# A change to a kernel

A Trainium2 kernel in raw Bass. Each change is traced through the code before it is run; then its result is given, and at the end why.

## The kernel

This version passes the check below. Parts that the changes do not touch are left out, as marked.

~~~python
from contextlib import ExitStack
import numpy as np
import concourse.bass as bass
from concourse import mybir
ALU = mybir.AluOpType
ACT = mybir.ActivationFunctionType
AX = mybir.AxisListType
F32 = mybir.dt.float32
F16 = mybir.dt.float16
BF16 = mybir.dt.bfloat16
P = 128
S = 100
E = 512
KC = E // P
H = 16
D = 128
HG = 4
NHG = H // HG
GB = 5
X_SCALE = 16.0
W_SCALE = 64.0
V_SCALE = 8.0
F = 1408
FC = F // P
NE = 8
R = 16
L = 128
CD = E // H
CV_SCALE = 32.0
H_SCALE = 8.0
LORA = 2.0
MEM = 53200
def tiles_of(nb):
    n = -(-nb * S // P)
    assert nb * S % n == 0
    return n, nb * S // n
class Tile:
    def __init__(self, count, hg, t, tm, ahead):
        self.count, self.hg, self.t, self.tm, self.ahead = count, hg, t, tm, ahead
        self.cols = slice(t * tm, (t + 1) * tm)
def first_tiles(nb, count, ahead):
    nt, tm = tiles_of(nb)
    return [Tile(count + t, 0, t, tm, ahead) for t in range(nt)]
def attention_plan(nb, nxt):
    nt, tm = tiles_of(nb)
    steps = NHG * nb
    proj, turn, wo = ([[] for _ in range(steps)] for _ in range(3))
    for hg in range(NHG):
        if hg + 1 < NHG:
            tiles = [Tile((hg + 1) * nt + t, hg + 1, t, tm, False) for t in range(nt)]
        else:
            tiles = first_tiles(nxt, NHG * nt, True) if nxt else []
        for tile in tiles:
            at = hg * nb + (tile.t if nb > nt else 0)
            proj[at].append(tile)
            turn[at + (nb > nt)].append(tile)
        for t in range(nt):
            last = -(-(t + 1) * tm // S) - 1
            wo[min(hg * nb + last + 1, steps - 1)].append(hg * nt + t)
    return proj, turn, wo
def decoder_layer(nc, x, wq, wk, wv, wo, q_scale, k_scale, ctxT_in, cwq, cwkv_in, cwo, wg, wu, wd,
                  ag, au, ad, bg, bu, bd, wr, x1, out):
    NB = x.shape[0] // S
    FULL, REST = NB // GB, NB % GB
    NT, TM = tiles_of(GB)
    GS = GB * S
    with ExitStack() as ctx:
        def sb(name, shape, dt):
            return ctx.enter_context(nc.sbuf_tensor(name, shape, dt))
        def sem(name):
            return ctx.enter_context(nc.semaphore(name))
        mem = sb("mem", [P, MEM], F32)
        class Cut:
            def __init__(self, at):
                self.at = at
            def __call__(self, shape, dt=F32):
                n = int(np.prod(shape))
                words = n if dt == F32 else (n + 1) // 2
                ap = mem[:, self.at:self.at + words]
                self.at += words
                assert self.at <= MEM, self.at
                if dt != F32:
                    ap = ap.bitcast(dt)
                names = "abcd"[:len(shape)]
                sizes = {k: v for k, v in zip(names, shape)}
                return ap.rearrange(f"p ({' '.join(names)}) -> p {' '.join(names)}", **sizes)
        cut = Cut(0)
# ... lines 88 to 97 left out
        wo_lo = cut([H, E], F16)
        xin = cut([NT, E])
        xres = cut([NT, E])
        xT_hi = cut([KC, GS], F16)
        xT_lo = cut([KC, GS], F16)
        xTn_hi = cut([KC, GS], F16)
        xTn_lo = cut([KC, GS], F16)
        stage_a = Cut(cut.at)([2, KC, 512])
        qkT = cut([2, HG, GS + 12])[:, :, :, 0:GS]
        oT_hi = cut([HG, GS], F16)
        oT_lo = cut([HG, GS], F16)
        v = cut([2, HG * D])
        qk = cut([2, 2 * HG, D])
# ... lines 111 to 123 left out
        cut = Cut(phase_start)
# ... lines 125 to 138 left out
        y = cut([NT, E])
        yT_hi, yT_lo = cut([KC, GS], F16), cut([KC, GS], F16)
        part_start = cut.at
        stage_b = Cut(part_start)([2, 2048])
        yn = cut([NT, E])
        shared_end = cut.at
        qpT = cut([KC, GS])
        ckT = cut([KC, GS])
        ctxT = cut([GS])
        cv = cut([GB, E])
        cprobs = cut([4, HG, S])
        cpT = cut([2, HG, S])
        cmx = cut([4, HG])
        cden = cut([2, H])
        crden = cut([2, H])
        on = cut([E])
        coT_hi, coT_lo = cut([KC, GS], F16), cut([KC, GS], F16)
        cut = Cut(shared_end)
        spread = yn[:, :, :].rearrange("p t (k e r) -> p t k e r", k=4, e=NE)
        rt = {n: cut([NT, NE]) for n in ("l", "p", "a", "b")}
        col = {n: cut([NT]) for n in ("m", "d", "r", "w1", "w2")}
        sel = cut([4, NT, NE])
        msk = cut([4, GS])
        tmp = cut([4, GS])
        am_hi, am_lo = cut([4, GS], F16), cut([4, GS], F16)
        hb_hi, hb_lo = cut([FC, GS], F16), cut([FC, GS], F16)
        gb = cut([GS])
        ub = cut([GS])
        gate = cut([3, GS])
        up = cut([2, GS])
        hh = cut([3, GS])
        hs_hi, hs_lo = cut([2, GS], F16), cut([2, GS], F16)
        d_hi, d_lo = cut([GS], F16), cut([GS], F16)
        ps = ctx.enter_context(nc.psum_tensor("ps", [P, 8, 512], F32))
        ps_qk, ps_T = ps[:, 0:2, :], ps[:, 2:4, :]
        ps_vw, ps_s, ps_pT, ps_o = (ps[:, b, :] for b in range(4, 8))
        names = ("ident0 ident half scales wld0 wld1 whi wlo qkl qks "
                 "xin xres bst mv var rstd xn lnT xhi xlo "
                 "xTc qkp raw sq ss ms rr qkn qkT qTe kTe vp ve s mx sub exp den rden norm pTp pTe "
                 "o ohi olo w add x1")
        s = {n: sem("s_" + n) for n in names.split()}
        names = ("wld0 wld1 whi wlo wkv mask rank y ctx out bst mv var rstd yn lnT lnhi lnlo "
                 "qp qpe ck cke v ve sc mx sub exp den rden pT pTe pv on oT ohi olo w x2 "
                 "rl lg top rexp chain spread mT mTe a am ahi alo base gb sg0 ub lora gs us sgs "
                 "h hhi hlo ad dt dsum dhi dlo yp add")
        c = {n: sem("c_" + n) for n in names.split()}
        block = ctx.enter_context(nc.Block())
        N_STEP, N_QK = NHG * GB, NHG * NT
        STATS_AT, NORM_AT, TURN_AT = N_STEP - 11, N_STEP - 10, (N_STEP - 8, N_STEP - 7)
        def turned_at(n, nxt):
            return [t for t in range(tiles_of(nxt)[0]) if n == TURN_AT[t // 2]] if nxt else []
        def self_attention(eng, group):
            with eng.Fori(0, FULL - 1) as g:
                group(g, GB, GB)
            group(FULL - 1, GB, REST)
            if REST:
                group(FULL, REST, 0)
        w_src = [w.rearrange("(c p) n -> p c n", p=P) for w in (wq, wk, wv)]
        wo_src = wo.rearrange("(h d) n -> d h n", d=D)
        PIECES = [(m, hg) for hg in range(NHG) for m in range(4)]
        B_PIECES = []
        def flat(ap):
            return ap if len(ap.shape) == 2 else ap.rearrange("p a b -> p (a b)")
        def add_pieces(hi, lo, src, chunks, width):
            step = max(1, 2048 // width)
            src = src.rearrange("(c p) n -> p c n", p=P)
            for a in range(0, chunks, step):
                b = min(chunks, a + step)
                B_PIECES.append((flat(hi)[:, a * width:b * width], flat(lo)[:, a * width:b * width],
                                 src[:, a:b, :], (b - a), width))
        add_pieces(cwq_hi, cwq_lo, cwq, KC, E)
        add_pieces(cwo_hi, cwo_lo, cwo, KC, E)
        add_pieces(wr_hi, wr_lo, wr, KC, NE)
        add_pieces(ag_hi, ag_lo, ag, KC, P)
        add_pieces(au_hi, au_lo, au, KC, P)
        add_pieces(wg_hi, wg_lo, wg, KC, F)
        add_pieces(wu_hi, wu_lo, wu, KC, F)
        add_pieces(bg_hi, bg_lo, bg, 1, F)
        add_pieces(bu_hi, bu_lo, bu, 1, F)
        add_pieces(ad_hi, ad_lo, ad, FC, P)
        add_pieces(wd_hi, wd_lo, wd, FC, E)
        add_pieces(bd_hi, bd_lo, bd, 1, E)
        GROUPS = FULL + (REST > 0)
        N_ALL_QK = FULL * NHG * NT + (NHG * tiles_of(REST)[0] if REST else 0)
        LINKS = 18
        def piece(m, hg, hi):
            if m < 3:
                return (wqkv_hi if hi else wqkv_lo)[:, :, m, hg * 512:(hg + 1) * 512]
            return (wo_hi if hi else wo_lo)[:, hg * HG:(hg + 1) * HG, :]
        @block.sync
        def _(sp):
            sp.dma_start(qks[:, 0:1], q_scale).then_inc(s["scales"], 16)
            sp.dma_start(qks[:, 1:2], k_scale).then_inc(s["scales"], 16)
            def rows_of(dram, t0, nb):
                nt, tm = tiles_of(nb)
                return dram[bass.ds(t0, nt * tm), :].rearrange("(t p) e -> p t e", p=tm)
            def load(buffer, dram, t0, nb, signal):
                nt, tm = tiles_of(nb)
                sp.dma_start(buffer[0:tm, 0:nt, :], rows_of(dram, t0, nb)).then_inc(s[signal], 16)
            def group(g, nb, nxt):
                nt, tm = tiles_of(nb)
                t0 = sp.snap(g * GS) if nxt == GB else g * GS
                load(xres, x, t0, nb, "xres")
                if nxt:
                    sp.wait_ge(s["lnT"], g * NT + nt)
                    load(xin, x[GS:, :], t0, nxt, "xin")
                sp.wait_ge(s["add"], g * N_QK + NHG * nt)
                sp.dma_start(rows_of(x1, t0, nb), xres[0:tm, 0:nt, :]).then_inc(s["x1"], 16)
                sp.wait_ge(s["x1"], g * 16 + 16)
            load(xin, x, 0, GB, "xin")
            for n, (m, hg) in enumerate(PIECES):
                if n >= 2:
                    sp.wait_ge(s["wlo"], n - 1)
                src = (w_src[m][:, :, hg * 512:(hg + 1) * 512] if m < 3
                       else wo_src[:, hg * HG:(hg + 1) * HG, :])
                sp.dma_start(stage_a[:, n % 2, :, :], src).then_inc(s[f"wld{n % 2}"], 16)
            self_attention(sp, group)
            sp.dma_start(cwkv[:, :], cwkv_in).then_inc(c["wkv"], 16)
            for n, (_, _, src, chunks, width) in enumerate(B_PIECES):
                if n >= 2:
                    sp.wait_ge(c["wlo"], n - 1)
                sp.dma_start(stage_b[:, n % 2, 0:chunks * width].rearrange(
                    "p (c n) -> p c n", c=chunks), src).then_inc(c[f"wld{n % 2}"], 16)
            def layer(g, nb):
                nt, tm = tiles_of(nb)
                t0 = sp.snap(g * GS) if nb == GB else g * GS
                b0 = sp.snap(g * GB) if nb == GB else g * GB
                src = x1[bass.ds(t0, nt * tm), :].rearrange("(t p) e -> p t e", p=tm)
                dst = out[bass.ds(t0, nt * tm), :].rearrange("(t p) e -> p t e", p=tm)
                keys = ctxT_in[bass.ds(b0, nb), :, 0:S].rearrange("b l k -> l b k")
                sp.wait_ge(c["out"], g * 16)
                sp.dma_start(y[0:tm, 0:nt, :], src).then_inc(c["y"], 16)
                sp.dma_start(ctxT[:, 0:nb * S].rearrange("l (b k) -> l b k", b=nb),
                             keys).then_inc(c["ctx"], 16)
                sp.wait_ge(c["add"], g * NT + nt)
                sp.dma_start(dst, y[0:tm, 0:nt, :]).then_inc(c["out"], 16)
            sp.wait_ge(c["wlo"], len(B_PIECES))
            with sp.Fori(0, FULL) as g:
                layer(g, GB)
            if REST:
                layer(FULL, REST)
            sp.wait_ge(c["out"], 16 * GROUPS)
        @block.gpsimd
        def _(pool):
            pool.memset(half[:, :], -0.5).then_inc(s["half"], 1)
            pool.memset(ident[:, :], 0.0).then_inc(s["ident0"], 1)
            pool.wait_ge(s["ident0"], 1)
            pool.affine_select(out=ident[:, :], in_=ident[:, :], compare_op=ALU.not_equal, fill=1.0,
                               base=0, pattern=[[-1, P]], channel_multiplier=1).then_inc(s["ident"], 1)
            pool.wait_ge(s["half"], 1)
            pool.memset(ident16[:, :], 0.0).then_inc(c["mask"], 1)
            pool.memset(mask[:, :, :], 0.0).then_inc(c["mask"], 1)
            pool.wait_ge(c["mask"], 2)
            pool.affine_select(out=ident16[:, :], in_=ident16[:, :], compare_op=ALU.not_equal,
                               fill=1.0, base=0, pattern=[[-1, P]],
                               channel_multiplier=1).then_inc(c["mask"], 1)
            pool.affine_select(out=mask[0:S, :, :], in_=mask[0:S, :, :], compare_op=ALU.is_ge,
                               fill=-1e30, base=0, pattern=[[0, HG], [-1, S]],
                               channel_multiplier=1).then_inc(c["mask"], 1)
            for e in range(NE):
                pool.memset(rank[:, :, e:e + 1], float(NE - e)).then_inc(c["rank"], 1)
            def ln_power(g, nb):
                nt, tm = tiles_of(nb)
                pool.wait_ge(s["var"], g + 1)
                pool.tensor_tensor(rstd[0:tm, 0:nt], var[0:tm, 0:nt], half[0:tm, 0:nt],
                                   ALU.pow).then_inc(s["rstd"], 1)
            def rms_power(b_qk, tile):
                i, tm = tile.count % 2, tile.tm
                pool.wait_ge(s["ms"], b_qk + tile.count + 1)
                pool.tensor_tensor(rr[0:tm, i, :], ms[0:tm, i, :], half[0:tm, 0:2 * HG],
                                   ALU.pow).then_inc(s["rr"], 1)
            def norm(b_step, n):
                pool.wait_ge(s["rden"], b_step + n + 1)
                pool.tensor_tensor(probs[0:S, n % 2, :, :], probs[0:S, n % 2, :, :],
                                   rden[0:S, :].unsqueeze(2).to_broadcast([S, HG, S]),
                                   ALU.mult).then_inc(s["norm"], 1)
            def group(g, nb, nxt):
                proj, _, _ = attention_plan(nb, nxt)
                b_step, b_qk, steps = g * N_STEP, g * N_QK, NHG * nb
                for n in range(steps):
                    for tile in (proj[n - 1] if n else []):
                        if nb > tiles_of(nb)[0]:
                            rms_power(b_qk, tile)
                    if n + 1 < steps or nxt:
                        norm(b_step, n + 1)
                    if nb == tiles_of(nb)[0]:
                        for tile in proj[n]:
                            rms_power(b_qk, tile)
                    if nxt and n == STATS_AT:
                        ln_power(g + 1, nxt)
            ln_power(0, GB)
            for tile in first_tiles(GB, 0, True):
                rms_power(0, tile)
            norm(0, 0)
            self_attention(pool, group)
            def layer(g, nb):
                nt, tm = tiles_of(nb)
                gs = nb * S
                for k in range(2):
                    pool.wait_ge(c["var"], g * 2 + k + 1)
                    pool.tensor_tensor(stats[3][0:tm, 0:nt], stats[2][0:tm, 0:nt], half[0:tm, 0:nt],
                                       ALU.pow).then_inc(c["rstd"], 1)
                for j in range(FC):
                    if j == 0:
                        pool.wait_ge(c["hlo"], g * 3 * FC)
                    for i in range(3):
                        if i == 0:
                            pool.wait_ge(c["sg0"], g * FC + j + 1)
                            pool.wait_ge(c["ub"], g * FC + j + 1)
                        else:
                            pool.wait_ge(c["sgs"], g * 2 * FC + 2 * j + i)
                            pool.wait_ge(c["us"], g * 2 * FC + 2 * j + i)
                        if j:
                            pool.wait_ge(c["hlo"], g * 3 * FC + 3 * (j - 1) + i + 1)
                        pool.tensor_tensor(hh[:, i, 0:gs], gate[:, i, 0:gs],
                                           ub[:, 0:gs] if i == 0 else up[:, i - 1, 0:gs],
                                           ALU.mult).then_inc(c["h"], 1)
            with pool.Fori(0, FULL) as g:
# ... lines 357 to 360 left out
        def _(act):
# ... lines 362 to 365 left out
            def rows_hi(b_t, t, tm):
                act.wait_ge(s["lnT"], b_t + t + 1)
                act.activation(xTn_hi[:, :, t * tm:(t + 1) * tm],
                               ps_T[:, t % 2, 0:KC * tm].rearrange("p (c t) -> p c t", c=KC),
                               ACT.Copy).then_inc(s["xhi"], 1)
            def take_raw(b_qk, tile):
                u, tm = tile.count, tile.tm
                src = ps_qk[0:tm, :, :].rearrange("p a (h d) -> p (a h) d", d=D)
                act.wait_ge(s["qkp"], b_qk + u + 1)
                if u:
                    act.wait_ge(s["ss"], b_qk + u)
                act.activation(sq[0:tm, :, :], src, ACT.Square).then_inc(s["sq"], 1)
                if u >= 2:
                    act.wait_ge(s["qkT"], b_qk + u - 1)
                act.activation(qk[0:tm, u % 2, :, :], src, ACT.Copy).then_inc(s["raw"], 1)
            def take_qT(b_qk, tile):
                act.wait_ge(s["qkT"], b_qk + tile.count + 1)
                act.activation(qkT[:, 0, :, tile.cols],
                               ps_T[:, 0, 0:HG * tile.tm].rearrange("p (h t) -> p h t", h=HG),
                               ACT.Copy, scale=qks[:, 2:3]).then_inc(s["qTe"], 1)
            def exponentials(b_step, n):
                act.wait_ge(s["sub"], b_step + n + 1)
                act.activation(probs[0:S, n % 2, :, :], probs[0:S, n % 2, :, :],
                               ACT.Exp).then_inc(s["exp"], 1)
            def take_v(b_step, n):
                act.wait_ge(s["vp"], b_step + n + 1)
                if n >= 2:
                    act.wait_ge(s["o"], b_step + n - 1)
                act.activation(v[0:S, n % 2, :], ps_vw[0:S, :], ACT.Copy,
                               scale=V_SCALE / (X_SCALE * W_SCALE)).then_inc(s["ve"], 1)
            def group(g, nb, nxt):
                proj, turn, _ = attention_plan(nb, nxt)
                b_step, b_qk, steps = g * N_STEP, g * N_QK, NHG * nb
                for n in range(steps):
                    b = n % nb
                    act.wait_ge(s["pTp"], b_step + n + 1)
                    if n:
                        act.wait_ge(s["o"], b_step + n)
                    act.activation(pT[0:S, :, :], ps_pT[0:S, 0:HG * S].rearrange(
                        "p (h t) -> p h t", h=HG), ACT.Copy).then_inc(s["pTe"], 1)
                    if n + 1 < steps or nxt:
                        exponentials(b_step, n + 1)
                        take_v(b_step, n + 1)
                    act.wait_ge(s["o"], b_step + n + 1)
                    act.activation(oT_hi[:, :, b * S:(b + 1) * S],
                                   ps_o[:, 0:HG * S].rearrange("p (h t) -> p h t", h=HG),
                                   ACT.Copy).then_inc(s["ohi"], 1)
                    for tile in proj[n]:
                        take_raw(b_qk, tile)
                    for tile in turn[n]:
                        take_qT(b_qk, tile)
                    for t in turned_at(n, nxt):
                        rows_hi(g * NT + NT, t, tiles_of(nxt)[1])
            for t in range(NT):
                rows_hi(0, t, TM)
# ... lines 421 to 433 left out
            def layer(g, nb):
                nt, tm = tiles_of(nb)
                gs = nb * S
                def take_hi(k):
                    for t in range(nt):
                        act.wait_ge(c["lnT"], g * 2 * NT + k * nt + t + 1)
                        act.activation(yT_hi[:, :, t * tm:(t + 1) * tm],
                                       ps[:, 6 + t % 2, 0:KC * tm].rearrange(
                                           "p (c t) -> p c t", c=KC),
                                       ACT.Copy).then_inc(c["lnhi"], 1)
# ... lines 444 to 483 left out
                for j in range(FC):
                    def half_h(i, jj):
                        n = g * 3 * FC + 3 * jj + i + 1
                        act.wait_ge(c["h"], n)
                        if i == 0:
                            act.activation(hb_hi[:, jj, 0:gs], hh[:, 0, 0:gs],
                                           ACT.Copy).then_inc(c["hhi"], 1)
                        else:
                            if jj:
                                act.wait_ge(c["ad"], g * FC + jj)
                            act.activation(hs_hi[:, i - 1, 0:gs], hh[:, i, 0:gs],
                                           ACT.Copy).then_inc(c["hhi"], 1)
# ... lines 496 to 525 left out
        def _(dve):
# ... lines 527 to 533 left out
            def ln_stats(g, nb):
                nt, tm = tiles_of(nb)
                dve.wait_ge(s["xin"], g * 16 + 16)
                for t in range(nt):
                    dve.bn_stats(bst[0:tm, t, :], xin[0:tm, t, :]).then_inc(s["bst"], 1)
                dve.wait_ge(s["bst"], g * NT + nt)
                dve.memset(var[0:tm, 0:nt], 0.0)
                for t in range(nt):
                    dve.bn_aggr(mv[0:tm, t, :], bst[0:tm, t, :]).then_inc(s["mv"], 1)
                dve.wait_ge(s["mv"], g * NT + nt)
                dve.tensor_scalar(var[0:tm, 0:nt], mv[0:tm, 0:nt, 1], 1e-5, 1 / X_SCALE ** 2, ALU.add,
                                  ALU.mult).then_inc(s["var"], 1)
            def ln_rows(g, nb):
                nt, tm = tiles_of(nb)
                dve.wait_ge(s["rstd"], g + 1)
                for t in range(nt):
                    dve.tensor_scalar(xin[0:tm, t, :], xin[0:tm, t, :], mv[0:tm, t, 0:1],
                                      rstd[0:tm, t:t + 1], ALU.subtract,
                                      ALU.mult).then_inc(s["xn"], 1)
            def rows_lo(b_t, t, tm):
                dve.wait_ge(s["xhi"], b_t + t + 1)
                dve.tensor_tensor(xTn_lo[:, :, t * tm:(t + 1) * tm],
                                  ps_T[:, t % 2, 0:KC * tm].rearrange("p (c t) -> p c t", c=KC),
                                  xTn_hi[:, :, t * tm:(t + 1) * tm],
                                  ALU.subtract).then_inc(s["xlo"], 1)
            def next_rows(b_t, nb):
                cols = slice(0, nb * S)
                dve.wait_ge(s["xlo"], b_t + tiles_of(nb)[0])
                dve.tensor_copy(xT_hi[:, :, cols], xTn_hi[:, :, cols]).then_inc(s["xTc"], 1)
                dve.tensor_copy(xT_lo[:, :, cols], xTn_lo[:, :, cols]).then_inc(s["xTc"], 1)
            def mean_square(b_qk, tile):
                u, i, tm = tile.count, tile.count % 2, tile.tm
                dve.wait_ge(s["sq"], b_qk + u + 1)
                dve.tensor_reduce(ss[0:tm, i, :], sq[0:tm, :, :], AX.X, ALU.add).then_inc(s["ss"], 1)
                dve.wait_ge(s["ss"], b_qk + u + 1)
                dve.tensor_scalar(ms[0:tm, i, :], ss[0:tm, i, :], 1.0 / D,
                                  1e-6 * (X_SCALE * W_SCALE) ** 2, ALU.mult,
                                  ALU.add).then_inc(s["ms"], 1)
            def scale_qk(b_qk, tile):
                u, i, tm = tile.count, tile.count % 2, tile.tm
                dve.wait_ge(s["rr"], b_qk + u + 1)
                dve.wait_ge(s["raw"], b_qk + u + 1)
                dve.tensor_tensor(qk[0:tm, i, :, :], qk[0:tm, i, :, :],
                                  rr[0:tm, i, :].unsqueeze(2).to_broadcast([tm, 2 * HG, D]),
                                  ALU.mult).then_inc(s["qkn"], 1)
            def take_kT(b_qk, tile):
                dve.wait_ge(s["qkT"], b_qk + tile.count + 1)
                dve.tensor_copy(qkT[:, 1, :, tile.cols],
                                ps_T[:, 1, 0:HG * tile.tm].rearrange("p (h t) -> p h t", h=HG)
                                ).then_inc(s["kTe"], 1)
            def subtract_max(b_step, n):
                sc = ps_s[0:S, 0:HG * S].rearrange("p (h t) -> p h t", h=HG)
                dve.wait_ge(s["s"], b_step + n + 1)
                dve.tensor_reduce(mx[0:S, :], sc, AX.X, ALU.max).then_inc(s["mx"], 1)
                if n >= 2:
                    dve.wait_ge(s["pTp"], b_step + n - 1)
                dve.wait_ge(s["mx"], b_step + n + 1)
                dve.tensor_tensor(probs[0:S, n % 2, :, :], sc,
                                  mx[0:S, :].unsqueeze(2).to_broadcast([S, HG, S]),
                                  ALU.subtract).then_inc(s["sub"], 1)
            def inverse_sum(b_step, n):
                dve.wait_ge(s["exp"], b_step + n + 1)
                dve.tensor_reduce(den[0:S, :], probs[0:S, n % 2, :, :], AX.X,
                                  ALU.add).then_inc(s["den"], 1)
                if n:
                    dve.wait_ge(s["norm"], b_step + n)
                dve.wait_ge(s["den"], b_step + n + 1)
                dve.reciprocal(rden[0:S, :], den[0:S, :]).then_inc(s["rden"], 1)
            def add_wo(b_qk, w, t, tm):
                dve.wait_ge(s["w"], b_qk + w + 1)
                if w:
                    dve.wait_ge(s["add"], b_qk + w)
                dve.scalar_tensor_tensor(out=xres[0:tm, t, :], in0=ps_vw[0:tm, :],
                                         scalar=1.0 / (V_SCALE * W_SCALE), in1=xres[0:tm, t, :],
                                         op0=ALU.mult, op1=ALU.add).then_inc(s["add"], 1)
            def group(g, nb, nxt):
                nt, tm = tiles_of(nb)
                proj, turn, wo_at = attention_plan(nb, nxt)
                b_step, b_qk, steps = g * N_STEP, g * N_QK, NHG * nb
                for n in range(steps):
                    for w in (wo_at[n - 1] if n else []):
                        if w == 0:
                            dve.wait_ge(s["xres"], g * 16 + 16)
                        add_wo(b_qk, w, w % nt, tm)
                    if n + 1 < steps or nxt:
                        subtract_max(b_step, n + 1)
                    ready = proj[n - 1] if n and nb > nt else []
                    for tile in ready:
                        mean_square(b_qk, tile)
                    if n + 1 < steps or nxt:
                        inverse_sum(b_step, n + 1)
                    for tile in ready:
                        scale_qk(b_qk, tile)
                    b = n % nb
                    dve.wait_ge(s["ohi"], b_step + n + 1)
                    dve.tensor_tensor(oT_lo[:, :, b * S:(b + 1) * S],
                                      ps_o[:, 0:HG * S].rearrange("p (h t) -> p h t", h=HG),
                                      oT_hi[:, :, b * S:(b + 1) * S],
                                      ALU.subtract).then_inc(s["olo"], 1)
                    if nb == nt:
                        for tile in proj[n]:
                            mean_square(b_qk, tile)
                            scale_qk(b_qk, tile)
                    if nxt and n == STATS_AT:
                        ln_stats(g + 1, nxt)
                    if nxt and n == NORM_AT:
                        ln_rows(g + 1, nxt)
                    if nxt and n == steps - 2:
                        dve.wait_ge(s["vp"], b_step + steps)
                        next_rows(g * NT + NT, nxt)
                    for tile in turn[n]:
                        take_kT(b_qk, tile)
                    for t in turned_at(n, nxt):
                        rows_lo(g * NT + NT, t, tiles_of(nxt)[1])
                for w in wo_at[steps - 1]:
                    add_wo(b_qk, w, w % nt, tm)
# ... lines 650 to 669 left out
            def layer(g, nb):
                nt, tm = tiles_of(nb)
                gs = nb * S
                def norm_rows(k):
# ... lines 674 to 744 left out
                def link(ins):
                    ins.then_inc(c["chain"], 1)
                    chain[0] = chain[0] + 1
                    dve.wait_ge(c["chain"], chain[0])
                def wide(name):
                    return col[name][0:tm, 0:nt].unsqueeze(2).to_broadcast([tm, nt, NE])
                lg, p, a, z = (rt[n][0:tm, 0:nt, :] for n in "lpab")
                link(dve.tensor_scalar(lg, ps[0:tm, 4, 0:nt * NE].rearrange("p (t e) -> p t e", e=NE),
                                       1 / (X_SCALE * W_SCALE), None, ALU.mult))
                link(dve.tensor_reduce(col["m"][0:tm, 0:nt], lg, AX.X, ALU.max))
                dve.tensor_tensor(p, lg, wide("m"), ALU.subtract).then_inc(c["top"], 1)
# ... lines 756 to 786 left out
                def lo_h(i, j):
                    dve.wait_ge(c["hhi"], g * 3 * FC + 3 * j + i + 1)
                    hi = hb_hi[:, j, 0:gs] if i == 0 else hs_hi[:, i - 1, 0:gs]
                    lo = hb_lo[:, j, 0:gs] if i == 0 else hs_lo[:, i - 1, 0:gs]
                    dve.tensor_tensor(lo, hh[:, i, 0:gs], hi, ALU.subtract).then_inc(c["hlo"], 1)
                for j in range(FC):
# ... lines 793 to 808 left out
                            lo_h(0, j)
                lo_h(1, FC - 1)
                lo_h(2, FC - 1)
                dve.wait_ge(c["ad"], g * FC + FC)
                for i in range(2):
                    dve.scalar_tensor_tensor(out=tmp[:, i, 0:gs], in0=ps[:, 6 + i, 0:gs],
                                             scalar=LORA / W_SCALE, in1=msk[:, 2 + i, 0:gs],
                                             op0=ALU.mult, op1=ALU.mult).then_inc(c["dt"], 1)
                dve.wait_ge(c["dt"], g * 2 + 2)
                dve.tensor_tensor(tmp[:, 0, 0:gs], tmp[:, 0, 0:gs], tmp[:, 1, 0:gs],
                                  ALU.add).then_inc(c["dsum"], 1)
                dve.wait_ge(c["dhi"], g + 1)
                dve.tensor_tensor(d_lo[:, 0:gs], tmp[:, 0, 0:gs], d_hi[:, 0:gs],
                                  ALU.subtract).then_inc(c["dlo"], 1)
                for t in range(nt):
                    dve.wait_ge(c["yp"], g * NT + t + 1)
                    dve.scalar_tensor_tensor(out=y[0:tm, t, :], in0=ps[0:tm, t, :],
                                             scalar=1 / (H_SCALE * W_SCALE), in1=y[0:tm, t, :],
                                             op0=ALU.mult, op1=ALU.add).then_inc(c["add"], 1)
            with dve.Fori(0, FULL) as g:
                layer(g, GB)
            if REST:
                layer(FULL, REST)
        @block.tensor
        def _(pe):
            pe.wait_ge(s["ident"], 1)
            pe.wait_ge(s["wlo"], len(PIECES))
            def three(out_ap, pairs, first=True):
                mm = None
                for i, (ah, al, bh, bl) in enumerate(pairs):
                    pe.matmul(out_ap, ah, bh, start=(i == 0), stop=False)
                    pe.matmul(out_ap, ah, bl, start=False, stop=False)
                    mm = pe.matmul(out_ap, al, bh, start=False, stop=(i == len(pairs) - 1))
                return mm
            def turn_rows(b_t, t, tm, b_qk=0, turned=0):
                pe.wait_ge(s["xn"], b_t + t + 1)
                if turned:
                    pe.wait_ge(s["qTe"], b_qk + turned)
                    pe.wait_ge(s["kTe"], b_qk + turned)
                if t >= 2:
                    pe.wait_ge(s["xlo"], b_t + t - 1)
                for c_ in range(KC):
                    mm = pe.transpose(ps_T[:, t % 2, c_ * tm:(c_ + 1) * tm],
                                      xin[0:tm, t, c_ * P:(c_ + 1) * P], ident[0:tm, 0:tm])
                mm.then_inc(s["lnT"], 1)
            def project_qk(b_qk, b_t, tile):
                u, tm = tile.count, tile.tm
                hi, lo = (xTn_hi, xTn_lo) if tile.ahead else (xT_hi, xT_lo)
                cols = slice(tile.hg * 512, (tile.hg + 1) * 512)
                if tile.ahead:
                    pe.wait_ge(s["xlo"], b_t + tile.t + 1)
                if u:
                    pe.wait_ge(s["raw"], b_qk + u)
                for m in range(2):
                    mm = three(ps_qk[0:tm, m, :], [
                        (hi[:, e, tile.cols], lo[:, e, tile.cols],
                         wqkv_hi[:, e, m, cols], wqkv_lo[:, e, m, cols]) for e in range(KC)])
                mm.then_inc(s["qkp"], 1)
            def turn_qk(b_qk, tile):
                u, tm = tile.count, tile.tm
                pe.wait_ge(s["qkn"], b_qk + u + 1)
                if u:
                    pe.wait_ge(s["qTe"], b_qk + u)
                    pe.wait_ge(s["kTe"], b_qk + u)
                for m in range(2):
                    for h in range(HG):
                        mm = pe.transpose(ps_T[:, m, h * tm:(h + 1) * tm],
                                          qk[0:tm, u % 2, m * HG + h, :], ident[0:tm, 0:tm])
                mm.then_inc(s["qkT"], 1)
            def scores(b_step, b_qk, n, nb, b, u):
                pe.wait_ge(s["qTe"], b_qk + u + 1)
                pe.wait_ge(s["kTe"], b_qk + u + 1)
                if n:
                    pe.wait_ge(s["sub"], b_step + n)
                for h in range(HG):
                    mm = pe.matmul(ps_s[0:S, h * S:(h + 1) * S],
                                   qkT[:, 0, h, b * S:(b + 1) * S],
                                   qkT[:, 1, h, b * S:(b + 1) * S], start=True, stop=True)
                mm.then_inc(s["s"], 1)
            def project_v(b_step, n, hg, b):
                three(ps_vw[0:S, :], [
                    (xT_hi[:, e, b * S:(b + 1) * S], xT_lo[:, e, b * S:(b + 1) * S],
                     wqkv_hi[:, e, 2, hg * 512:(hg + 1) * 512],
                     wqkv_lo[:, e, 2, hg * 512:(hg + 1) * 512])
                    for e in range(KC)]).then_inc(s["vp"], 1)
            def group(g, nb, nxt):
                nt, tm = tiles_of(nb)
                proj, turn, wo_at = attention_plan(nb, nxt)
                b_step, b_qk, steps = g * N_STEP, g * N_QK, NHG * nb
                added = turned = rows = 0
                for n in range(steps):
                    hg, b = (n + 1) // nb, (n + 1) % nb
                    own = n + 1 < steps
                    if own:
                        scores(b_step, b_qk, n + 1, nb, b, hg * nt + -(-S * (b + 1) // tm) - 1)
                    elif nxt:
                        scores(b_step, b_qk, steps, nxt, 0, N_QK)
                    pe.wait_ge(s["norm"], b_step + n + 1)
                    if n:
                        pe.wait_ge(s["pTe"], b_step + n)
                    for h in range(HG):
                        mm = pe.transpose(ps_pT[0:S, h * S:(h + 1) * S],
                                          probs[0:S, n % 2, h, :], ident[0:S, 0:S])
                    mm.then_inc(s["pTp"], 1)
                    if own or nxt:
                        pe.wait_ge(s["ve"], b_step + n + 1)
                        if added:
                            pe.wait_ge(s["add"], b_qk + added)
                        if own:
                            project_v(b_step, n + 1, hg, b)
                        else:
                            pe.wait_ge(s["xTc"], g * 2 + 4)
                            project_v(b_step, n + 1, 0, 0)
                    pe.wait_ge(s["pTe"], b_step + n + 1)
                    pe.wait_ge(s["ve"], b_step + n + 1)
                    if n:
                        pe.wait_ge(s["olo"], b_step + n)
                    for h in range(HG):
                        mm = pe.matmul(ps_o[:, h * S:(h + 1) * S],
                                       v[0:S, n % 2, h * D:(h + 1) * D],
                                       pT[0:S, h, :], start=True, stop=True)
                    mm.then_inc(s["o"], 1)
                    for tile in proj[n]:
                        project_qk(b_qk, g * NT + NT, tile)
                    for tile in turn[n]:
                        if nxt and n > TURN_AT[0]:
                            pe.wait_ge(s["xlo"], g * NT + NT + rows)
                        turn_qk(b_qk, tile)
                        turned = tile.count + 1
                    for t in turned_at(n, nxt):
                        turn_rows(g * NT + NT, t, tiles_of(nxt)[1], b_qk, turned)
                        rows = t + 1
                    for w in wo_at[n]:
                        h_, t = w // nt, w % nt
                        b_last = -(-(t + 1) * tm // S) - 1
                        pe.wait_ge(s["olo"], b_step + h_ * nb + b_last + 1)
                        pe.wait_ge(s["ve"], b_step + n + 1 + (own or nxt > 0))
                        if w:
                            pe.wait_ge(s["add"], b_qk + w)
                        three(ps_vw[0:tm, :], [
                            (oT_hi[:, h, t * tm:(t + 1) * tm], oT_lo[:, h, t * tm:(t + 1) * tm],
                             wo_hi[:, h_ * HG + h, :], wo_lo[:, h_ * HG + h, :])
                            for h in range(HG)]).then_inc(s["w"], 1)
                        added += 1
                if nxt:
                    pe.wait_ge(s["add"], b_qk + NHG * nt)
            for t in range(NT):
                turn_rows(0, t, TM)
            tiles = first_tiles(GB, 0, True)
            for tile in tiles:
                project_qk(0, 0, tile)
                if tile.t:
                    turn_qk(0, tiles[tile.t - 1])
            turn_qk(0, tiles[-1])
            scores(0, 0, 0, GB, 0, 0)
            pe.wait_ge(s["xTc"], 2)
            project_v(0, 0, 0, 0)
            self_attention(pe, group)
            pe.wait_ge(c["wlo"], len(B_PIECES))
            pe.wait_ge(c["wkv"], 16)
            pe.wait_ge(c["mask"], 4)
            pe.wait_ge(c["rank"], NE)
            def layer(g, nb):
                nt, tm = tiles_of(nb)
                gs = nb * S
                def turn_rows(k):
                    for t in range(nt):
                        pe.wait_ge(c["yn"], g * 2 * NT + k * nt + t + 1)
                        if t >= 2:
                            pe.wait_ge(c["lnlo"], g * 2 * NT + k * nt + t - 1)
                        for e in range(KC):
                            mm = pe.transpose(ps[:, 6 + t % 2, e * tm:(e + 1) * tm],
                                              yn[0:tm, t, e * P:(e + 1) * P], ident[0:tm, 0:tm])
                        mm.then_inc(c["lnT"], 1)
                def wide(out_ap, w_hi, w_lo, a, b):
                    return three(out_ap, [(w_hi[:, e, a:b], w_lo[:, e, a:b],
                                           yT_hi[:, e, 0:gs], yT_lo[:, e, 0:gs]) for e in range(KC)])
                turn_rows(0)
                pe.wait_ge(c["lnlo"], g * 2 * NT + nt)
                for m in range(KC):
                    wide(ps[:, m, 0:gs], cwq_hi, cwq_lo, m * P, (m + 1) * P).then_inc(c["qp"], 1)
                pe.wait_ge(c["ctx"], (g + 1) * 16)
                for m in range(KC):
                    if m >= 2:
                        pe.wait_ge(c["cke"], g * KC + m - 1)
                    pe.matmul(ps[:, 4 + m % 2, 0:gs], cwkv[:, m * P:(m + 1) * P], ctxT[:, 0:gs],
                              start=True, stop=True).then_inc(c["ck"], 1)
                for b in range(nb):
                    if b >= 2:
                        pe.wait_ge(c["ve"], g * GB + b - 1)
                    pe.matmul(ps[0:S, 6 + b % 2, :], ctxT[:, b * S:(b + 1) * S], cwkv[:, E:2 * E],
                              start=True, stop=True).then_inc(c["v"], 1)
                pe.wait_ge(c["qpe"], g * KC + KC)
                pe.wait_ge(c["cke"], g * KC + KC)
                for b in range(nb + 2):
                    if b < nb:
                        for i in range(4):
                            pe.wait_ge(c["sub"], g * 4 * GB + max(4 * (b - 1) + i + 1, 0))
                            pe.matmul(ps[0:S, i, 0:HG * S], ident16[0:S, 0:S],
                                      mask[0:S, :, :].rearrange("p h k -> p (h k)"),
                                      start=True, stop=False)
                        for m in range(KC):
                            for i in range(4):
                                r0 = i * CD
                                mm = pe.matmul(ps[0:S, i, m * S:(m + 1) * S],
                                               qpT[r0:r0 + CD, m, b * S:(b + 1) * S],
                                               ckT[r0:r0 + CD, m, b * S:(b + 1) * S],
                                               start=False, stop=(m == KC - 1))
                                if m == KC - 1:
                                    mm.then_inc(c["sc"], 1)
                    if b >= 2:
                        pe.wait_ge(c["on"], g * GB + b - 1)
                        pe.wait_ge(c["ve"], g * GB + nb)
                        if b >= 4:
                            pe.wait_ge(c["olo"], g * GB + b - 3)
                        for e in range(KC):
                            mm = pe.transpose(ps[:, 6 + b % 2, e * S:(e + 1) * S],
                                              on[0:S, e * P:(e + 1) * P], ident[0:S, 0:S])
                        mm.then_inc(c["oT"], 1)
                    if 1 <= b <= nb:
                        def mix(i):
                            n = 4 * (b - 1) + i
                            pe.wait_ge(c["pTe"], g * 4 * GB + n + 1)
                            if i == 0:
                                pe.wait_ge(c["on"], g * GB + b - 1)
                                pe.wait_ge(c["ve"], g * GB + nb)
                            for m in range(KC):
                                h = 4 * m + i
                                mm = pe.matmul(ps[0:S, 5, h * CD:(h + 1) * CD], cpT[0:S, n % 2, m, :],
                                               cv[0:S, b - 1, h * CD:(h + 1) * CD],
                                               start=True, stop=True)
                            mm.then_inc(c["pv"], 1)
                        for i in range(4):
                            n = 4 * (b - 1) + i
                            pe.wait_ge(c["exp"], g * 4 * GB + n + 1)
# ... lines 1044 to 1052 left out
                for t in range(nt):
                    if t >= 2:
                        pe.wait_ge(c["x2"], g * NT + t - 1)
                    three(ps[0:tm, 6 + t % 2, :], [
                        (coT_hi[:, e, t * tm:(t + 1) * tm], coT_lo[:, e, t * tm:(t + 1) * tm],
                         cwo_hi[:, e, :], cwo_lo[:, e, :]) for e in range(KC)]).then_inc(c["w"], 1)
                turn_rows(1)
                pe.wait_ge(c["lnlo"], g * 2 * NT + 2 * nt)
                for t in range(nt):
# ... lines 1062 to 1076 left out
                def down_factors(j):
                    pe.wait_ge(c["hlo"], g * 3 * FC + 3 * j + 3)
                    for i in range(2):
                        pe.matmul(ps[:, 6 + i, 0:gs], ad_hi[:, j, :], hs_hi[:, i, 0:gs],
                                  start=(j == 0), stop=False)
                        pe.matmul(ps[:, 6 + i, 0:gs], ad_hi[:, j, :], hs_lo[:, i, 0:gs],
                                  start=False, stop=False)
                        mm = pe.matmul(ps[:, 6 + i, 0:gs], ad_lo[:, j, :], hs_hi[:, i, 0:gs],
                                       start=False, stop=(j == FC - 1))
                    mm.then_inc(c["ad"], 1)
# ... lines 1087 to 1124 left out
def kernel(x, ctx_512, L0_attn_wq, L0_attn_wk, L0_attn_wv, L0_attn_wo, L0_attn_q_scale,
# ... lines 1126 to 1128 left out
    from concourse.bass_utils import run_bass_kernel_spmd
    def rows(w):
        return np.asarray(w).reshape(-1, np.asarray(w).shape[-1])
    B = x.shape[0]
    laid = {
        "x": rows(x),
        "wq": np.asarray(L0_attn_wq).reshape(E, H * D),
        "wk": np.asarray(L0_attn_wk).reshape(E, H * D),
# ... lines 1137 to 1146 left out
        "wd": np.asarray(L0_ffn_Wd).T,
        "ag": rows(L0_ffn_Ag).T,
        "au": rows(L0_ffn_Au).T,
        "ad": rows(L0_ffn_Ad).T,
        "bg": rows(np.asarray(L0_ffn_Bg).transpose(0, 2, 1)),
        "bu": rows(np.asarray(L0_ffn_Bu).transpose(0, 2, 1)),
        "bd": rows(np.asarray(L0_ffn_Bd).transpose(0, 2, 1)),
        "wr": np.asarray(L0_ffn_Wr).T,
    }
    nc = bacc.Bacc("TRN2", target_bir_lowering=False, num_devices=1)
    laid = {n: np.ascontiguousarray(a) for n, a in laid.items()}
    args = [nc.dram_tensor(f"in_{n}", a.shape, F32, kind="ExternalInput").ap()
            for n, a in laid.items()]
    args.append(nc.dram_tensor("x1", (B * S, E), F32, kind="Internal").ap())
    args.append(nc.dram_tensor("out", (B * S, E), F32, kind="ExternalOutput").ap())
# ... lines 1162 to 1165 left out
~~~

## The check

Each version is built for the chip and then run in the instruction-level simulator with its race detector on. The run must end, and the outputs must be finite and agree with the reference within bounds. A version can fail by a data race, a semaphore race, a deadlock, NaN or inf, wrong values, a read of memory that it has not written, or a refusal by the build. The simulator fills memory that was never written with NaN and refuses most reads of bytes that still belong to an earlier tile.

## Change 1, to the kernel above

~~~diff
--- before.py
+++ after.py
@@ -232,20 +232,22 @@
             def rows_of(dram, t0, nb):
                 nt, tm = tiles_of(nb)
                 return dram[bass.ds(t0, nt * tm), :].rearrange("(t p) e -> p t e", p=tm)
-            def load(buffer, dram, t0, nb, signal):
-                nt, tm = tiles_of(nb)
-                sp.dma_start(buffer[0:tm, 0:nt, :], rows_of(dram, t0, nb)).then_inc(s[signal], 16)
+            def load(buffer, src, nb, signal):
+                nt, tm = tiles_of(nb)
+                sp.dma_start(buffer[0:tm, 0:nt, :], src).then_inc(s[signal], 16)
             def group(g, nb, nxt):
                 nt, tm = tiles_of(nb)
                 t0 = sp.snap(g * GS) if nxt == GB else g * GS
-                load(xres, x, t0, nb, "xres")
+                here, there = rows_of(x, t0, nb), rows_of(x1, t0, nb)
+                ahead = rows_of(x[GS:, :], t0, nxt) if nxt else None
+                load(xres, here, nb, "xres")
                 if nxt:
                     sp.wait_ge(s["lnT"], g * NT + nt)
-                    load(xin, x[GS:, :], t0, nxt, "xin")
+                    load(xin, ahead, nxt, "xin")
                 sp.wait_ge(s["add"], g * N_QK + NHG * nt)
-                sp.dma_start(rows_of(x1, t0, nb), xres[0:tm, 0:nt, :]).then_inc(s["x1"], 16)
+                sp.dma_start(there, xres[0:tm, 0:nt, :]).then_inc(s["x1"], 16)
                 sp.wait_ge(s["x1"], g * 16 + 16)
-            load(xin, x, 0, GB, "xin")
+            load(xin, rows_of(x, 0, GB), GB, "xin")
             for n, (m, hg) in enumerate(PIECES):
                 if n >= 2:
                     sp.wait_ge(s["wlo"], n - 1)
@@ -896,6 +898,16 @@
                 proj, turn, wo_at = attention_plan(nb, nxt)
                 b_step, b_qk, steps = g * N_STEP, g * N_QK, NHG * nb
                 added = turned = rows = 0
+                def turn_tiles(n):
+                    nonlocal turned, rows
+                    for tile in turn[n]:
+                        if nxt and n > TURN_AT[0]:
+                            pe.wait_ge(s["xlo"], g * NT + NT + rows)
+                        turn_qk(b_qk, tile)
+                        turned = tile.count + 1
+                    for t in turned_at(n, nxt):
+                        turn_rows(g * NT + NT, t, tiles_of(nxt)[1], b_qk, turned)
+                        rows = t + 1
                 for n in range(steps):
                     hg, b = (n + 1) // nb, (n + 1) % nb
                     own = n + 1 < steps
@@ -930,14 +942,9 @@
                     mm.then_inc(s["o"], 1)
                     for tile in proj[n]:
                         project_qk(b_qk, g * NT + NT, tile)
-                    for tile in turn[n]:
-                        if nxt and n > TURN_AT[0]:
-                            pe.wait_ge(s["xlo"], g * NT + NT + rows)
-                        turn_qk(b_qk, tile)
-                        turned = tile.count + 1
-                    for t in turned_at(n, nxt):
-                        turn_rows(g * NT + NT, t, tiles_of(nxt)[1], b_qk, turned)
-                        rows = t + 1
+                    late = nb > nt and not proj[n]
+                    if not late:
+                        turn_tiles(n)
                     for w in wo_at[n]:
                         h_, t = w // nt, w % nt
                         b_last = -(-(t + 1) * tm // S) - 1
@@ -950,6 +957,8 @@
                              wo_hi[:, h_ * HG + h, :], wo_lo[:, h_ * HG + h, :])
                             for h in range(HG)]).then_inc(s["w"], 1)
                         added += 1
+                    if late:
+                        turn_tiles(n)
                 if nxt:
                     pe.wait_ge(s["add"], b_qk + NHG * nt)
             for t in range(NT):
~~~

### Trace

1. Hunks in diff order.
 - Sync queue, `load`: takes a ready access pattern `src` in place of `dram, t0`. It touches `xres`, `xin` and semaphores `xres`, `xin`.
 - Sync queue, `group`: `here`, `there`, `ahead` are formed before the first transfer. The three transfers and their waits keep their places.
 - Sync queue, first load: `load(xin, rows_of(x, 0, GB), GB, "xin")`.
 - Tensor queue, `group`: new closure `turn_tiles(n)` with `nonlocal turned, rows`. It touches `ps_T` (banks 2, 3), reads `qk` and `xin`, waits `xn`, `xlo`, `qkn`, `qTe`, `kTe`, and increments `qkT`, `lnT`.
 - Tensor queue, after `project_qk`: `late = nb > nt and not proj[n]`. If not late, the turn stays before the `wo` matmuls.
 - Tensor queue, after `added += 1`: if late, the turn comes after the `wo` matmuls (`ps_vw`, bank 4, semaphore `w`).

2. Sync hunks. `t0` is still `sp.snap(g * GS)` when `nxt == GB`, and it is made before `rows_of` uses it. `here` covers rows t0 to t0+499 as `[125, 4, 512]`. `ahead` uses `x[GS:, :]` with `nxt`, the same arguments that the old `load` passed. With `nxt` 0, `ahead` is None and `if nxt:` skips its only use. The shape `buffer[0:tm, 0:nt, :]` is still derived from the same row count as its source. The waits `lnT`, `add`, `x1` still stand before the same transfers, so forming the patterns early moves no memory access. This closes.

3. Constants. `tiles_of(5)`: 500/128 rounds up to 4, so nt = 4, tm = 125. N_STEP = 20, N_QK = 16, and TURN_AT = (12, 13).
 With nb = 5 and nt = 4, `proj[at]` has at = 5·hg + t, so entries lie at n mod 5 = 0..3. `turn[at + 1]` lies at n mod 5 = 1..4.
 For `wo`, last = 1, 2, 3, 4 for t = 0..3, so tile t goes to 5·hg + 2, 3, 4, 5, capped at 19. Hence wo[4] = [2], wo[9] = [6], wo[14] = [10], wo[18] = [13], and wo[19] = [14, 15].
 With `nxt` = 5, `late` holds at n = 4, 9, 14, 19, and each of these has one tile to turn: t = 3.

4. Closure state. `turned` and `rows` are assigned before the `def` in `group`, so `nonlocal` binds them. `turned_at` is non-empty only at n = 12 and 13, where proj[12] and proj[13] hold tiles of hg 3. `late` is therefore false there, and `turn_rows` keeps its place. This closes.

5. First late trip, n = 4 (semaphore values relative to the group's base). Does the moved turn starve the `wo` matmul in front of it?
 The tensor queue for w = 2 (t = 2, b_last = 3) waits `olo` >= 4, `ve` >= 6, `add` >= 2.
 `olo` 4 comes from the vector queue's step 3. `add` 2 is `add_wo(1)`, from `for w in (wo_at[n - 1] if n else [])` at the start of its step 4. `ve` 6 is `take_v(b_step, n + 1)` on the scalar queue in step 4, before its `take_qT`.
 None of these sits behind `qkT` of the tile being turned. After w, the tensor queue turns tile 7, and vector `take_kT` and scalar `take_qT` go on. `add_wo(2)` follows in vector step 5. It closes.

6. Bank 4 in the same trip: the next writer is `project_v` of step 5, behind `pe.wait_ge(s["add"], b_qk + added)` with added = 3. That increment is `add_wo(2)`, the reader. The moved turn uses banks 2 and 3, still behind `qTe` and `kTe` of the preceding tile, so no accumulation or bank conflict arises from the exchange.

7. Middle trips, n = 9 (w = 6, `add` >= 6) and n = 14 (w = 10, `add` >= 10). `add_wo(5)` and `add_wo(9)` stand at the start of vector steps 9 and 14, as in step 5. At n = 14 the turn also waits `xlo` >= g·4 + 4 + 4; the increments come from `rows_lo` in vector steps 12 and 13, already passed. These close.

8. Last trip, n = 19, with `nxt` = 5. This one differs because wo[19] has two entries. Does the second wait on something behind the turn?
 First w = 14 (t = 2, b_last = 3): `olo` >= 19 from vector step 18. `ve` >= 21 comes from `take_v(b_step, 20)`, whose `vp` comes from the `project_v` issued earlier in tensor step 19. `add` >= 14 comes from `add_wo(13)` at the start of vector step 19. All are reachable, and `w` becomes 15.
 Then w = 15 (t = 3, b_last = 4): `olo` >= 20, from vector step 19, is reachable. `if w: pe.wait_ge(s["add"], b_qk + w)` requires `add` >= 15, the increment of `add_wo(14)`.

9. Where does `add_wo(14)` stand on the vector queue? Not at the start of a step: `for w in wo_at[steps - 1]: add_wo(b_qk, w, w % nt, tm)` comes after the whole loop over n. Before it, within step 19, stands `for tile in turn[n]: take_kT(b_qk, tile)`.
 The tile is count 19, since NHG·nt = 16 and t = 3. `take_kT` waits `s["qkT"]` >= b_qk + 20. That increment is `mm.then_inc(s["qkT"], 1)` of `turn_qk` for tile 19, which `if late: turn_tiles(n)` now places after w = 15.

10. The cycle: the tensor queue holds at `add` >= 15 before w = 15. The vector queue holds at `qkT` >= 20 before `add_wo(14)`. Each increment lies behind the other queue's wait. Can another instruction raise either one? `add` is incremented only in `add_wo`, and `qkT` only in `turn_qk`, both in program order on these queues. The Trainium skill's PSUM page calls the vector queue strict FIFO. It also lets the tensor queue pull weight loads ahead, while matmuls stay in program order, so neither queue passes its wait. In the old order the turn came first: `qkT` reached 20, `take_kT` ran, `add_wo(14)` followed, and w = 15 could go.

11. Is the path taken? `with eng.Fori(0, FULL - 1)` runs `group(g, GB, GB)` whenever FULL is at least 2, and its first iteration reaches n = 19. For the call `group(FULL - 1, GB, REST)`, taken alone, the outcome depends on REST. REST = 4 has four tiles and meets the same cycle. REST of 3 or less places its last turn at n = 18 or earlier, where w = 13 needs only `add` >= 13 from the start of vector step 18. The batch size is not printed, but the rolled loop over full groups points to FULL of 2 or more.

12. Remaining places. In the REST group nb equals nt, so `late` is false and the old order holds. In the last group, with `nxt` 0, `late` holds for n = 15..19 but `turn` is empty. The left-out lines of `kernel` and `layer` are not needed here: both queues stop in the first group.

13. Weighing. The sync hunks and the late trips at n = 4, 9, 14 hold. The one fault is the cycle at n = 19, which is certain on every schedule and involves no race before it. The forecast is that the tensor and vector queues stop on `add` and `qkT` at the end of the first group: a deadlock.

Verdict before the run: it deadlocks (chance of passing: 3 in 100).

### Result

The version deadlocked.

~~~text
DeadlockException: Deadlock detected!
simulate(): machine quiescent with 32 timeline(s) still parked — deadlock:
  core 0 I-112: parked on SemWait { wait: SyncWait { sync_type: semaphore, id: 146, ant_name: Some("s_add"), wait_mode: sem_ge_reg, wait_value: None, wait_reg: Some("SP_tmp_109") }, receive_overhead_ns: 0 }
  core 0 I-1395: parked on SemWait { wait: SyncWait { sync_type: semaphore, id: 128, ant_name: Some("s_qkT"), wait_mode: sem_ge_reg, wait_value: None, wait_reg: Some("Activation_tmp_1373") }, receive_overhead_ns: 8 }
  core 0 I-250: parked on SemWait { wait: SyncWait { sync_type: semaphore, id: 138, ant_name: Some("s_rden"), wait_mode: sem_ge_reg, wait_value: None, wait_reg: Some("Pool_tmp_247") }, receive_overhead_ns: 35 }
  core 0 I-3434: parked on SemWait { wait: SyncWait { sync_type: semaphore, id: 128, ant_name: Some("s_qkT"), wait_mode: sem_ge_reg, wait_value: None, wait_reg: Some("DVE_tmp_3417") }, receive_overhead_ns: 7 }
  core 0 I-7044: parked on SemWait { wait: SyncWait { sync_type: semaphore, id: 146, ant_name: Some("s_add"), wait_mode: sem_ge_reg, wait_value: None, wait_reg: Some("PE_tmp_6509") }, receive_overhead_ns: 29 }
[cut]
~~~

## Trying a fix

Steps 9 and 10 found this fault. In the message PE is parked on `s_add` (15) before w = 15, DVE and Activation on `s_qkT` (20); Pool on `s_rden` and SP on `s_add` follow. The wait values are in registers, unprinted. The turn must precede w = 15.

~~~diff
--- before.py
+++ after.py
@@ -958,4 +958,7 @@
                             for h in range(HG)]).then_inc(s["w"], 1)
                         added += 1
+                        if late:
+                            turn_tiles(n)
+                            late = False
                     if late:
                         turn_tiles(n)
~~~

At n = 19 the turn now follows w = 14, which needs only `add` 14 from the start of vector step 19. Then `qkT` reaches 20, `take_kT` and `add_wo(14)` run, and w = 15 may go. Trips 4, 9 and 14 have one entry and keep the changed order. The trailing `if late` serves an empty list. Banks and counts are unchanged; a second fault hidden in the later phase is the remaining risk. Chance of passing: 95 in 100.

The patched version passed the check.

The run confirms that turning tile 19 between w = 14 and w = 15 cures the cycle; it was not run on a chip. No order beyond need is added. Given up is the late place against w = 15. The sync hunks were not tested alone. The forecast's "needs only `add` 14" is false: w = 14 also waits `olo` >= 19 and `ve` >= 21. No other late trip of the full group has two entries.

## Why change 1 failed

The rule comes from the code: a queue may not wait for an increment that the other queue gives only after an increment still ahead on the first queue. Before the change, turning stood in front of the whole `wo` loop, so `take_kT` was served before any such wait. A chip would hang too: the Trainium skill's hang page lists an unsatisfiable set of semaphore waits as a cause, and its PSUM page gives the VectorE queue as strict FIFO.

The trace in hindsight. Steps 8 to 10 decided it, and their numbers hold on a recount. Step 11 inferred "FULL of 2 or more" from the rolled loop, since the batch size is not printed. The waits of the message compare with registers, as waits built in that loop's body would, which supports the inference without giving the batch size. Its "needs only `add` >= 13" leaves out that w = 13 also waits `olo` >= 18 and `ve` >= 20; neither stands behind the moved turn. The patched version keeps the late turns at n = 4, 9 and 14 whole, and its pass supports steps 5 to 7.

To carry over. When a block that increments one semaphore is moved past waits on another, find the increment that serves each of those waits and see that no wait for the moved block stands in front of it. Check every trip, and above all one that holds more entries than the rest, as `min(..., steps - 1)` makes the last one here.
